# A change to a kernel

A Trainium2 kernel in Tile for eight cores. Each change is traced through the code before it is run; then its result is given, and at the end why.

## The inputs

From the reference program:

~~~python
kernel_name = 'mk_decoder_postln_d1_seqx_r8_ff77a2'
~~~

The reference program's inputs, by name, type and shape, before any split over the cores:

~~~text
x: bfloat16 [128, 64, 128]
ctx_1024: bfloat16 [128, 64, 128]
L0_attn_W_in: bfloat16 [384, 128]
L0_attn_W_out: bfloat16 [128, 128]
L0_attn_ln_g: bfloat16 [128]
L0_attn_ln_b: bfloat16 [128]
L0_xattn_ln1_g: bfloat16 [128]
L0_xattn_ln1_b: bfloat16 [128]
L0_xattn_ln2_g: bfloat16 [128]
L0_xattn_ln2_b: bfloat16 [128]
L0_xattn_Wq: bfloat16 [128, 1024]
L0_xattn_Wkv: bfloat16 [128, 2048]
L0_xattn_Wo: bfloat16 [1024, 128]
L0_ffn_W1: bfloat16 [8, 128, 512]
L0_ffn_b1: bfloat16 [8, 512]
L0_ffn_W2: bfloat16 [8, 512, 128]
L0_ffn_b2: bfloat16 [8, 128]
L0_ffn_Wg: bfloat16 [128, 8]
L0_ffn_bg: bfloat16 [8]
~~~

## The kernel

This version passes the check below.

~~~python
import numpy as np
import ml_dtypes
from concourse import bass, mybir
FP = mybir.dt.float32
BF = mybir.dt.bfloat16
AF = mybir.ActivationFunctionType
ALU = mybir.AluOpType
AX = mybir.AxisListType
LAG = 5
M1 = -1.0
NT = 8
EPS = 1e-5
SAFE = float(2.0 ** 64)
V_ON_DVE = (1, 3)
SPLIT = ((1, 6), (1, 7))
BLOCKS = [(0, 4), (4, 4)]
def input_shard_spec():
    ax = ("core_a", "core_b", "hbm")
    return {"x": (ax, None, None), "ctx_1024": (ax, None, None)}
def kernel(tc, ins, outs):
    with tc.nc.allow_low_precision(reason="bf16 matmul operands"):
        _body(tc, ins, outs)
def _tables():
    inv = 1.0 / 10000.0 ** (np.arange(0, 64, 2, dtype=np.float32) / 64)
    fr = np.arange(64, dtype=np.float32)[:, None] * inv[None, :]
    fr = np.repeat(fr, 2, axis=-1)
    sg = np.tile(np.array([-1.0, 1.0], np.float32), 32)
    cs = np.concatenate([np.cos(fr), np.sin(fr) * sg], axis=1)
    cs = np.concatenate([cs, cs], axis=0)
    blk = np.kron(np.eye(2), np.ones((64, 64)))
    eye = np.eye(128)
    return np.concatenate([eye, 2 * eye, blk, cs], axis=1).astype(ml_dtypes.bfloat16)
def _sel():
    s = np.zeros((16, 16, 128), np.float32)
    for j in range(16):
        s[j, j, :] = 1.0
    return s.reshape(16, 2048).astype(ml_dtypes.bfloat16)
def _body(tc, ins, outs):
    nc = tc.nc
    V, S, G, T = nc.vector, nc.scalar, nc.gpsimd, nc.tensor
    tab_d = nc.inline_tensor(_tables(), name="tab_const")
    sel_d = nc.inline_tensor(_sel(), name="sel_const")
    with (
        tc.sbuf_pool(name="const", bufs=1) as cp,
        tc.sbuf_pool(name="w2", bufs=2) as wp,
        tc.sbuf_pool(name="w3", bufs=3) as wp3,
        tc.sbuf_pool(name="w6", bufs=6) as wp6,
        tc.psum_pool(name="pb", bufs=4) as pb,
        tc.psum_pool(name="pm", bufs=4) as pm,
    ):
        whole = tc.block(schedule_with_timeline_sim=True)
        whole.__enter__()
        xv = ins["x"].rearrange("b s d -> (b s) d").rearrange("(t p) d -> p t d", p=128)
        cv = ins["ctx_1024"].rearrange("b s d -> (b s) d").rearrange("(t p) d -> p t d", p=128)
        X = cp.tile([128, NT, 128], BF, name="X")
        C = cp.tile([128, NT, 128], BF, name="C")
        tab = cp.tile([128, 512], BF, name="tab")
        win = cp.tile([128, 3, 128], BF, name="win")
        vecA = cp.tile([2, 128], BF, name="vecA")
        vecB = cp.tile([4, 128], BF, name="vecB")
        wq = cp.tile([128, 1024], BF, name="wq")
        wkv = cp.tile([128, 2048], BF, name="wkv")
        wout = cp.tile([128, 128], BF, name="wout")
        nc.sync.dma_start(out=X[:, 0:2, :], in_=xv[:, 0:2, :])
        nc.sync.dma_start(out=tab[:], in_=tab_d[:, :])
        nc.sync.dma_start(out=win[:], in_=ins["L0_attn_W_in"].rearrange("(c p) d -> p c d", p=128))
        for i, n in enumerate(["L0_attn_ln_g", "L0_attn_ln_b"]):
            nc.sync.dma_start(out=vecA[i:i + 1, :], in_=ins[n][:].unsqueeze(0))
        nc.sync.dma_start(out=C[:, 0:2, :], in_=cv[:, 0:2, :])
        nc.sync.dma_start(out=wq[:], in_=ins["L0_xattn_Wq"][:, :])
        nc.sync.dma_start(out=wkv[:, 0:1024], in_=ins["L0_xattn_Wkv"][:, 0:1024])
        nc.sync.dma_start(out=wout[:], in_=ins["L0_attn_W_out"][:, :])
        for i, n in enumerate(["L0_xattn_ln1_g", "L0_xattn_ln1_b", "L0_xattn_ln2_g", "L0_xattn_ln2_b"]):
            nc.sync.dma_start(out=vecB[i:i + 1, :], in_=ins[n][:].unsqueeze(0))
        nc.sync.dma_start(out=X[:, 2:4, :], in_=xv[:, 2:4, :])
        nc.sync.dma_start(out=C[:, 2:4, :], in_=cv[:, 2:4, :])
        nc.sync.dma_start(out=wkv[:, 1024:2048], in_=ins["L0_xattn_Wkv"][:, 1024:2048])
        nc.sync.dma_start(out=X[:, 4:8, :], in_=xv[:, 4:8, :])
        nc.sync.dma_start(out=C[:, 4:8, :], in_=cv[:, 4:8, :])
        wo = cp.tile([128, 8, 128], BF, name="wo")
        nc.sync.dma_start(out=wo[:], in_=ins["L0_xattn_Wo"].rearrange("(p c) d -> p c d", c=8))
        wg = cp.tile([128, 8], BF, name="wg")
        nc.sync.dma_start(out=wg[:], in_=ins["L0_ffn_Wg"][:, :])
        bg = cp.tile([128, 8], BF, name="bg")
        nc.sync.dma_start(out=bg[:], in_=ins["L0_ffn_bg"][:].unsqueeze(0).to_broadcast([128, 8]))
        b2 = cp.tile([128, 128], BF, name="b2")
        nc.gpsimd.memset(b2[:], 0.0)
        nc.sync.dma_start(out=b2[0:8, :], in_=ins["L0_ffn_b2"][:, :])
        gTs = {}
        for k in (0, 1, "r"):
            gTs[k] = cp.tile([128, 4, 128], BF, name=f"gT{k}")
            nc.gpsimd.memset(gTs[k][:], 0.0)
        b1r = cp.tile([8, 512], BF, name="b1r")
        nc.sync.dma_start(out=b1r[:], in_=ins["L0_ffn_b1"][:, :])
        w1 = cp.tile([128, 8, 512], BF, name="w1")
        nc.sync.dma_start(out=w1[:], in_=ins["L0_ffn_W1"].rearrange("e d f -> d e f"))
        w2 = cp.tile([128, 8, 4, 128], BF, name="w2")
        nc.sync.dma_start(out=w2[:], in_=ins["L0_ffn_W2"].rearrange("e (p c) d -> p e c d", c=4))
        sel = cp.tile([16, 16, 128], BF, name="sel")
        nc.sync.dma_start(out=sel[:].rearrange("p a b -> p (a b)"), in_=sel_d[:, :])
        idn, idn2, blk = tab[:, 0:128], tab[:, 128:256], tab[:, 256:384]
        cos, sin = tab[:, 384:448], tab[:, 448:512]
        nh = cp.tile([128, 16], FP, name="nh")
        V.memset(nh[:], -0.5)
        ones = cp.tile([128, 128], BF, name="ones")
        V.memset(ones[:], 1.0)
        NV = 8
        Vt = cp.tile([128, NV, 16, 66], BF, name="Vt")
        V.memset(Vt[:, :, :, 64:66], 1.0)
        X2T = cp.tile([128, NT * 128], BF, name="X2T")
        warm = cp.tile([128, 1], FP, name="warm")
        S.activation(warm[:], nh[:, 0:1], AF.Exp)
        def rstd(out, var, n, eps=EPS):
            ve = wp6.tile([128, 16], FP, name="ve")
            V.tensor_scalar(ve[:, 0:n], var, scalar1=eps, scalar2=None, op0=ALU.add)
            G.tensor_tensor(out, ve[:, 0:n], nh[:, 0:n], op=ALU.pow)
        col = cp.tile([128, 6], FP, name="col")
        winT = cp.tile([128, 384], BF, name="winT")
        woutT = cp.tile([128, 128], BF, name="woutT")
        KVT = cp.tile([128, 16, 128], BF, name="KVT")
        X1 = cp.tile([128, NT, 128], BF, name="X1")
        Mt = cp.tile([128, 16, 128], BF, name="Mt")
        def stats(src, n):
            mv = wp6.tile([128, 4, 2], FP, name="mv")
            for i in range(n):
                st = wp6.tile([128, 6], FP, name="st")
                V.bn_stats(st[:], src(i))
                V.bn_aggr(mv[:, i, :], st[:])
            return mv
        def lnapply(eng, out, src, mean, rs):
            eng.tensor_scalar(out, src, scalar1=mean, scalar2=rs, op0=ALU.subtract, op1=ALU.mult)
        def vec_cols(v, i0, n):
            pv = pm.tile([128, 8], BF, name="m")
            T.transpose(pv[:, 0:n], v[:], idn[0:n, 0:n])
            V.tensor_copy(col[:, i0:i0 + n], pv[:, 0:n])
        def win_prep():
            pw = pm.tile([128, 512], BF, name="m")
            for c in range(3):
                T.transpose(pw[:, c * 128:(c + 1) * 128], win[:, c, :], idn)
            V.tensor_copy(winT[:], pw[:, 0:384])
        def wout_prep():
            pw2 = pm.tile([128, 128], BF, name="m")
            T.transpose(pw2[:], wout[:], idn)
            S.copy(woutT[:], pw2[:])
        ops = []
        def us(x):
            return (x - 22.4) / 1.5
        def at(when, fn):
            ops.append((when, len(ops), fn))
        class Rec:
            pass
        def stage1(t0, n, early, plan):
            r = Rec()
            def s_x():
                r.mv = stats(lambda i: X[:, t0 + i, :], n)
                r.rs = wp.tile([128, 2], FP, name="rsx")
                rstd(r.rs[:, 0:n], r.mv[:, 0:n, 1], n)
            def s_c():
                r.mc = stats(lambda i: C[:, t0 + i, :], n)
                r.rc = wp.tile([128, 2], FP, name="rsc")
                rstd(r.rc[:, 0:n], r.mc[:, 0:n, 1], n)
            def s_zx():
                r.z = wp.tile([128, n, 128], BF, name=f"zx{n}")
                for i in range(n):
                    lnapply(V if early else G, r.z[:, i, :], X[:, t0 + i, :], r.mv[:, i, 0:1], r.rs[:, i:i + 1])
            def s_zc():
                r.zc = wp.tile([128, n, 128], BF, name=f"zc{n}")
                for i in range(n):
                    lnapply(V if early else G, r.zc[:, i, :], C[:, t0 + i, :], r.mc[:, i, 0:1], r.rc[:, i:i + 1])
            def s_xt():
                p = pm.tile([128, n, 128], BF, name="m")
                for i in range(n):
                    T.transpose(p[:, i, :], r.z[:, i, :], idn)
                r.xnT = wp.tile([128, n, 128], BF, name=f"xnT{n}")
                S.activation(r.xnT[:], p[:], AF.Identity, scale=col[:, 0:1], bias=col[:, 1:2])
                r.qkv = wp.tile([128, n, 384], BF, name=f"qkv{n}")
                r.ss = wp.tile([128, 2, n], FP, name=f"ss{n}")
                r.rn = wp.tile([128, 2, n], FP, name=f"rn{n}")
            def s_ct():
                pc = pm.tile([128, n, 128], BF, name="m")
                for i in range(n):
                    T.transpose(pc[:, i, :], r.zc[:, i, :], idn)
                S.activation(KVT[:, 2 * t0:2 * t0 + 2 * n, 0:64], pc[:].rearrange("p t (b k) -> p (t b) k", b=2), AF.Identity, scale=col[:, 2:3], bias=col[:, 3:4])
            def s_qkv(i):
                pq = pb.tile([128, 512], FP, name="b")
                T.matmul(pq[:, 0:384], lhsT=r.xnT[:, i, :], rhs=winT[:], start=True, stop=True)
                S.copy(r.qkv[:, i, :], pq[:, 0:384])
            def s_ss(i):
                for j in range(2):
                    sq = wp.tile([128, 128], BF, name="sq")
                    hv = r.qkv[:, i, j * 128:(j + 1) * 128]
                    V.tensor_tensor_reduce(out=sq[:], in0=hv, in1=hv, op0=ALU.mult, op1=ALU.add, scale=1.0, scalar=1e-6, accum_out=r.ss[:, j, i:i + 1])
            def s_rn():
                G.tensor_tensor(r.rn[:].rearrange("p j i -> p (j i)"), r.ss[:].rearrange("p j i -> p (j i)"), nh[:, 0:2 * n], op=ALU.pow)
            def s_rot():
                qk4 = r.qkv[:, :, 0:256].rearrange("p t (q r) -> p t q r", q=2)[:, :, :, 0:64]
                t2 = wp.tile([128, n, 2, 64], BF, name=f"t2{n}")
                E = V
                sn2 = sin.rearrange("p (i two) -> p i two", two=2)
                src = qk4.rearrange("p t q (i two) -> p t q i two", two=2)
                dst = t2[:].rearrange("p t q (i two) -> p t q i two", two=2)
                for o in range(2):
                    E.tensor_tensor(dst[:, :, :, :, o], src[:, :, :, :, 1 - o], sn2[:, :, o].unsqueeze(1).unsqueeze(1).to_broadcast([128, n, 2, 32]), op=ALU.mult)
                E.tensor_tensor(qk4, qk4, cos.unsqueeze(1).unsqueeze(1).to_broadcast([128, n, 2, 64]), op=ALU.mult)
                E.tensor_tensor(qk4, qk4, t2[:], op=ALU.add)
            def s_kv():
                r.kvp = wp.tile([128, n, 128], BF, name=f"kvp{n}")
                for i in range(n):
                    V.scalar_tensor_tensor(r.kvp[:, i, :], in0=r.qkv[:, i, 128:256], scalar=r.rn[:, 1, i:i + 1], in1=r.qkv[:, i, 256:384], op0=ALU.mult, op1=ALU.mult)
            def s_pa():
                r.pa = pm.tile([128, n, 128], FP, name="m")
                T.matmul(r.pa[:].rearrange("p a b -> p (a b)"), lhsT=blk, rhs=r.kvp[:].rearrange("p a b -> p (a b)"), start=True, stop=True)
                r.y = wp.tile([128, n, 128], BF, name=f"y{n}")
                for i in range(n):
                    V.scalar_tensor_tensor(r.y[:, i, :], in0=r.qkv[:, i, 0:128], scalar=r.rn[:, 0, i:i + 1], in1=r.pa[:, i, :], op0=ALU.mult, op1=ALU.mult)
            def s_yt():
                py = pm.tile([128, n, 128], BF, name="m")
                for i in range(n):
                    T.transpose(py[:, i, :], r.y[:, i, :], idn)
                r.yT = wp.tile([128, n, 128], BF, name=f"yT{n}")
                S.copy(r.yT[:], py[:])
            def s_u():
                r.pu = pm.tile([128, n, 128], FP, name="m")
                for i in range(n):
                    T.matmul(r.pu[:, i, :], lhsT=r.yT[:, i, :], rhs=woutT[:], start=True, stop=False)
                    T.matmul(r.pu[:, i, :], lhsT=idn2, rhs=X[:, t0 + i, :], start=False, stop=True)
                r.mu = stats(lambda i: r.pu[:, i, :], n)
                ve2 = wp.tile([128, 2, n], FP, name=f"ve2{n}")
                V.tensor_scalar(ve2[:, 0, :], r.mu[:, 0:n, 1], scalar1=EPS, scalar2=None, op0=ALU.add)
                V.tensor_scalar(ve2[:, 1, :], r.mu[:, 0:n, 1], scalar1=1.0 + EPS, scalar2=EPS * EPS, op0=ALU.mult, op1=ALU.add)
                r.rs2 = wp.tile([128, 2, n], FP, name=f"rs2{n}")
                r.cc = wp.tile([128, n], FP, name=f"cc{n}")
                r.ve2 = ve2
                G.tensor_tensor(r.rs2[:, 1, :], ve2[:, 1, :], nh[:, 0:n], op=ALU.pow)
            def s_zl():
                r.zl = wp.tile([128, n, 128], BF, name=f"zl{n}")
                for i in range(n):
                    lnapply(V, r.zl[:, i, :], r.pu[:, i, :], r.mu[:, i, 0:1], r.rs2[:, 1, i:i + 1])
            def s_lt():
                pl = pm.tile([128, n, 128], BF, name="m")
                for i in range(n):
                    T.transpose(pl[:, i, :], r.zl[:, i, :], idn)
                S.activation(KVT[:, 2 * t0:2 * t0 + 2 * n, 64:128], pl[:].rearrange("p t (b k) -> p (t b) k", b=2), AF.Identity, scale=col[:, 4:5], bias=col[:, 5:6])
            def s_x1():
                G.tensor_tensor(r.rs2[:, 0, :], r.ve2[:, 0, :], nh[:, 0:n], op=ALU.pow)
                G.tensor_tensor(r.cc[:], r.rs2[:, 0, :], r.rs2[:, 1, :], op=ALU.mult)
                G.tensor_tensor(r.cc[:], r.cc[:], r.ve2[:, 1, :], op=ALU.mult)
                for i in range(n):
                    G.tensor_scalar(X1[:, t0 + i, :], r.zl[:, i, :], scalar1=r.cc[:, i:i + 1], scalar2=None, op0=ALU.mult)
            fns = dict(x=s_x, c=s_c, zx=s_zx, zc=s_zc, xt=s_xt, ct=s_ct, q0=lambda: s_qkv(0), q1=lambda: s_qkv(1), s0=lambda: s_ss(0), s1=lambda: s_ss(1),
                       rn=s_rn, rot=s_rot, kv=s_kv, pa=s_pa, yt=s_yt, u=s_u, zl=s_zl, lt=s_lt, x1=s_x1)
            for (when, k) in plan:
                at(when, fns[k])
        qT = cp.tile([128, 8, 128], BF, name="qT")
        kT = cp.tile([128, 8, 128], BF, name="kT")
        def wm_t(src, dst, half):
            p = pm.tile([128, 4, 128], BF, name="m")
            for c in range(4):
                cc = 4 * half + c
                T.transpose(p[:, c, :], src[:, cc * 128:(cc + 1) * 128], idn)
            S.copy(dst[:, 4 * half:4 * half + 4, :], p[:])
        def wm_m(half):
            mv = Mt[:].rearrange("p (c two) d -> p c two d", two=2)
            pe = pb.tile([128, 4, 128], FP, name="b")
            pd = pb.tile([128, 4, 128], FP, name="b")
            for k in range(4):
                c = 4 * half + k
                T.matmul(pe[:, k, :], lhsT=qT[0:64, c, :], rhs=kT[0:64, c, :], start=True, stop=True)
                T.matmul(pd[:, k, :], lhsT=qT[64:128, c, :], rhs=kT[64:128, c, :], start=True, stop=True)
            S.copy(mv[:, 4 * half:4 * half + 4, 0, :], pe[:])
            S.copy(mv[:, 4 * half:4 * half + 4, 1, :], pd[:])
        X2 = cp.tile([128, NT, 128], BF, name="X2")
        gates = cp.tile([128, NT, 8], FP, name="gates")
        acc = cp.tile([128, NT, 128], FP, name="acc")
        tiles = {}
        rall = cp.tile([128, NT, 16], FP, name="rall")
        def a_init(t):
            st = Rec()
            st.QK = wp3.tile([128, 2, 16, 64], BF, name="QK")
            tiles[t] = st
            st.vs = t
            st.kv = KVT[:, 2 * t:2 * t + 2, :]
            st.x1, st.x2, st.x2T = X1[:, t, :], X2[:, t, :], X2T[:, t * 128:(t + 1) * 128]
        def a_qk(t, i):
            st = tiles[t]
            lT = st.kv[:, :, 64:128]
            p = pb.tile([128, 4, 128], FP, name="b")
            for h in range(4):
                T.matmul(p[:, h, :], lhsT=Mt[:, i * 4 + h, :], rhs=lT, start=True, stop=True)
            S.copy(st.QK[:, :, i * 4:i * 4 + 4, :].rearrange("p b h q -> p h b q"), p[:].rearrange("p h (b q) -> p h b q", b=2))
        def a_v(t, i):
            b, n = i // 2, i % 2
            vs = (2 * tiles[t].vs + b) % NV
            p = pb.tile([128, 512], FP, name="b")
            T.matmul(p[:], lhsT=tiles[t].kv[:, b, :], rhs=wkv[:, 1024 + n * 512:1024 + (n + 1) * 512], start=True, stop=True)
            dst = Vt[:, vs, 8 * n:8 * n + 8, 0:64]
            src = p[:].rearrange("p (h d) -> p h d", h=8)
            if i in V_ON_DVE:
                V.tensor_copy(dst, src)
            else:
                S.copy(dst, src)
        def a_max(t, i):
            st = tiles[t]
            if i == 0:
                st.mx = wp3.tile([128, 16], FP, name="mx")
            p = pb.tile([128, 4, 128], FP, name="b")
            for b in range(2):
                for k in range(2):
                    T.matmul(p[:, b * 2 + k, :], lhsT=st.QK[:, b, 4 * i + 2 * k:4 * i + 2 * k + 2, :], rhs=st.kv[:, b, :], start=True, stop=True)
            V.reduce_max(st.mx[:, 4 * i:4 * i + 4], p[:], axis=AX.X)
        def a_maxT(t):
            st = tiles[t]
            nm = wp.tile([128, 16], BF, name="nm")
            V.tensor_scalar(nm[:], st.mx[:], scalar1=-1.0, scalar2=None, op0=ALU.mult)
            p = pm.tile([16, 128], BF, name="m")
            T.transpose(p[:], nm[:], idn)
            st.mT = wp3.tile([16, 128], BF, name="mT")
            V.tensor_copy(st.mT[:], p[:])
        def b_s(t, i, tm=False):
            st = tiles[t]
            if i == 0:
                st.PT = wp.tile([128, 4, 2, 4, 64], BF, name="PT")
                st.On = wp.tile([128, 16, 64], BF, name="On")
            p = pb.tile([128, 2, 4, 64], FP, name="b")
            for b in range(2):
                T.matmul(p[:, b], lhsT=st.kv[:, b, :], rhs=st.QK[:, b, 4 * i:4 * i + 4, :], start=True, stop=not tm)
                if tm:
                    for k in range(2):
                        T.matmul(p[:, b, 2 * k:2 * k + 2, :], lhsT=sel[:, i * 4 + b * 2 + k, :], rhs=st.mT[:], start=False, stop=(k == 1))
            S.activation(st.PT[:, i].rearrange("p b h q -> p (b h q)"), p[:].rearrange("p b h q -> p (b h q)"), AF.Exp, scale=0.125)
        def b_o(t, i0, tm=False):
            st = tiles[t]
            ps = {}
            for i in (i0, i0 + 1):
                ps[i] = pm.tile([128, 4, 66], FP, name="m")
                for h in range(4):
                    for b in range(2):
                        T.matmul(ps[i][64 * b:64 * b + 64, h, 0:65], lhsT=st.PT[:, i, b, h, :], rhs=Vt[:, (2 * st.vs + b) % NV, 4 * i + h, 0:65], start=True, stop=True)
            for i in (i0, i0 + 1):
                r = wp.tile([128, 4], FP, name="r")[:] if tm else rall[:, t, 4 * i:4 * i + 4]
                V.reciprocal(r, ps[i][:, :, 64])
                V.tensor_tensor(st.On[:, 4 * i:4 * i + 4, :], ps[i][:, :, 0:64], r.unsqueeze(2).to_broadcast([128, 4, 64]), op=ALU.mult)
        def c_piece(t, i):
            st = tiles[t]
            if i == 0:
                pt = pm.tile([128, 8, 128], BF, name="m")
                Of = st.On[:].rearrange("p h d -> p (h d)").rearrange("p (j c) -> p c j", c=8)
                for c in range(8):
                    T.transpose(pt[:, c, :], Of[:, c, :], idn)
                st.OT = wp.tile([128, 8, 128], BF, name="OT")
                V.tensor_copy(st.OT[:], pt[:])
            elif i == 1:
                st.pu = pm.tile([128, 128], FP, name="m")
                for c in range(8):
                    T.matmul(st.pu[:], lhsT=st.OT[:, c, :], rhs=wo[:, c, :], start=(c == 0), stop=False)
                T.matmul(st.pu[:], lhsT=idn, rhs=st.x1, start=False, stop=True)
                st.mv = stats(lambda _: st.pu[:], 1)
                st.rs = wp.tile([128, 1], FP, name="rso")
                rstd(st.rs[:], st.mv[:, 0, 1:2], 1)
            elif i == 2:
                lnapply(V, st.x2, st.pu[:], st.mv[:, 0, 0:1], st.rs[:])
            else:
                p2 = pm.tile([128, 128], BF, name="m")
                T.transpose(p2[:], st.x2, idn)
                V.tensor_copy(st.x2T, p2[:])
        views = {}
        for bi, (t0, nb) in enumerate(BLOCKS):
            views[bi] = (X2T[:, t0 * 128:(t0 + nb) * 128], gates[:, t0:t0 + nb, :], acc[:, t0:t0 + nb, :])
        def toks(bi, w):
            return views[bi][0].rearrange("p (j w) -> p w j", w=4)[:, w, :]
        rts = {}
        def r_logits(bi):
            nb = 4
            rt = rts[bi] = Rec()
            pg = pm.tile([128, 4, 8], FP, name="m")
            for w in range(nb):
                T.matmul(pg[:, w, :], lhsT=toks(bi, w), rhs=wg[:], start=True, stop=True)
            lg = rt.lg = wp.tile([128, 4, 8], FP, name="lg")
            V.tensor_tensor(lg[:, 0:nb, :], pg[:, 0:nb, :], bg[:].unsqueeze(1).to_broadcast([128, nb, 8]), op=ALU.add)
            m8 = rt.m8 = wp.tile([128, 4, 8], FP, name="m8")
            for w in range(nb):
                V.max(out=m8[:, w, :], in_=lg[:, w, :])
            df = wp.tile([128, 4], FP, name="df")
            V.tensor_tensor(df[:, 0:nb], m8[:, 0:nb, 0], m8[:, 0:nb, 1], op=ALU.subtract)
            th = rt.th = wp.tile([128, 4], FP, name="th")
            S.activation(th[:, 0:nb], df[:, 0:nb], AF.Tanh, scale=0.5)
        def r_gates(bi):
            nb = 4
            rt = rts[bi]
            lg, m8, th = rt.lg, rt.m8, rt.th
            g2 = wp.tile([128, 4], FP, name="g2")
            V.tensor_scalar(g2[:, 0:nb], th[:, 0:nb], scalar1=-0.5, scalar2=0.5, op0=ALU.mult, op1=ALU.add)
            eq = wp.tile([128, 4, 8], FP, name="eq")
            ge = wp.tile([128, 4, 8], FP, name="ge")
            def bc(ap):
                return ap.unsqueeze(2).to_broadcast([128, nb, 8])
            V.tensor_tensor(eq[:, 0:nb], lg[:, 0:nb], bc(m8[:, 0:nb, 0]), op=ALU.is_equal)
            V.tensor_tensor(ge[:, 0:nb], lg[:, 0:nb], bc(m8[:, 0:nb, 1]), op=ALU.is_ge)
            V.tensor_tensor(eq[:, 0:nb], eq[:, 0:nb], bc(th[:, 0:nb]), op=ALU.mult)
            V.tensor_tensor(eq[:, 0:nb], eq[:, 0:nb], bc(g2[:, 0:nb]), op=ALU.add)
            V.tensor_tensor(views[bi][1], eq[:, 0:nb], ge[:, 0:nb], op=ALU.mult)
            gb = rt.gb = wp.tile([128, 4, 8], BF, name="gb")
            V.tensor_copy(gb[:, 0:nb], views[bi][1])
        def r_gt(bi):
            nb = 4
            rt = rts[bi]
            gb = rt.gb
            pgt = pm.tile([8, 4, 128], BF, name="m")
            for w in range(nb):
                T.transpose(pgt[:, w, :], gb[:, w, :], idn)
            rt.gT = gTs[bi]
            V.tensor_copy(rt.gT[0:8], pgt[:])
        def r_acc(bi):
            nb = 4
            gT = rts[bi].gT
            pz = pm.tile([128, 4, 128], FP, name="m")
            for w in range(nb):
                T.matmul(pz[:, w, :], lhsT=gT[:, w, :], rhs=b2[:], start=True, stop=False)
                T.matmul(pz[:, w, :], lhsT=toks(bi, w), rhs=idn, start=False, stop=True)
            V.tensor_copy(views[bi][2], pz[:, 0:nb])
        hs = {}
        def f_h(bi, e, c):
            t0, nb = BLOCKS[bi]
            n = nb * 128
            if c == 0 and (bi, e) not in hs:
                hs[bi, e] = wp3.tile([128, 4, 512], BF, name="hT")
            w1e = w1[:, e, :].rearrange("p (j c) -> p c j", c=4)
            p = pb.tile([128, 512], FP, name="b")
            T.matmul(p[:, 0:n], lhsT=w1e[:, c, :], rhs=X2T[:, t0 * 128:t0 * 128 + n], start=True, stop=True)
            S.activation(hs[bi, e][:, c, 0:n], p[:, 0:n], AF.Gelu, bias=b1c[:, c, e:e + 1])
        def f_half(e, c, half):
            t0, nb = BLOCKS[1]
            if (c, half) == (0, 0):
                hs[1, e] = wp3.tile([128, 4, 512], BF, name="hT")
            p = pb.tile([128, 512], FP, name="b")
            xs = X2T[:, t0 * 128:(t0 + nb) * 128].rearrange("p (j w) -> p j w", w=4)[:, :, 2 * half:2 * half + 2]
            T.matmul(p[:, 0:256], lhsT=w1[:, e, :].rearrange("p (j c) -> p c j", c=4)[:, c, :], rhs=xs, start=True, stop=True)
            S.activation(hs[1, e][:, c, 256 * half:256 * half + 256], p[:, 0:256], AF.Gelu, bias=b1c[:, c, e:e + 1])
        def f_y(bi, e, w):
            t0, nb = BLOCKS[bi]
            n = nb * 128
            py = pm.tile([128, 1, 128], FP, name="m")
            hv = hs[bi, e][:, :, 0:n].rearrange("p c (j w) -> p c w j", w=nb)
            if (bi, e) in SPLIT:
                hv = hs[bi, e][:].rearrange("p c (a j w) -> p c a w j", a=2, w=2)[:, :, w // 2]
            for c in range(4):
                T.matmul(py[:, 0, :], lhsT=hv[:, c, w % 2 if (bi, e) in SPLIT else w, :], rhs=w2[:, e, c, :], start=(c == 0), stop=(c == 3))
            t = t0 + w
            V.scalar_tensor_tensor(acc[:, t, :], in0=py[:, 0, :], scalar=gates[:, t, e:e + 1], in1=acc[:, t, :], op0=ALU.mult, op1=ALU.add)
        of = outs[0].rearrange("(r b) s d -> r (b s) d", r=8)
        fin = {}
        def f_stat(t):
            fin[t] = stats(lambda i: acc[:, t, :], 1)
        def f_norm(bi, w0, n):
            t0, nb = BLOCKS[bi]
            rs = wp3.tile([128, 4], FP, name="rsf")
            ve = wp6.tile([128, 16], FP, name="ve")
            for i in range(n):
                V.tensor_scalar(ve[:, i:i + 1], fin[t0 + w0 + i][:, 0, 1:2], scalar1=EPS, scalar2=None, op0=ALU.add)
            G.tensor_tensor(rs[:, 0:n], ve[:, 0:n], nh[:, 0:n], op=ALU.pow)
            X3 = cp.tile([128, n, 128], BF, name=f"X3_{bi}_{w0}")
            for i in range(n):
                t = t0 + w0 + i
                lnapply(V, X3[:, i, :], acc[:, t, :], fin[t][:, 0, 0:1], rs[:, i:i + 1])
            every = cp.tile([128, 8, n, 128], BF, name=f"every{bi}_{w0}")
            with tc.collective(replica_groups=[list(range(8))], shared_outs=[every[:]], sems=1) as cc:
                (recv,) = cc.sems
                inc = cc.remote_dma_broadcast_einops(every[:], X3[:], remote_sem=recv, repeat="R p t f -> S p R t f")
                cc.wait_inc(recv, inc, acquire=[every[:]])
            dst = of[:, t0 * 128:(t0 + nb) * 128, :].rearrange("r (p w) d -> p r w d", w=nb)[:, :, w0:w0 + n, :].rearrange("p r w d -> p r (w d)")
            nc.sync.dma_start(out=dst, in_=every[:].rearrange("p r w d -> p r (w d)"))
        epsc = cp.tile([128, 1], FP, name="epsc")
        V.memset(epsc[:], EPS)
        tl = Rec()
        tl.mv, tl.rs, tl.x3, tl.ev = {}, {}, {}, {}
        def t_table():
            tl.warm = cp.tile([128, 1], FP, name="warm2")
            S.activation(tl.warm[:], hs[1, 7][:, 3, 0:1], AF.Sqrt, scale=0.0, bias=epsc[:])
        def t_stat(w0):
            t0 = BLOCKS[1][0]
            tl.mv[w0] = stats(lambda i: acc[:, t0 + w0 + i, :], 2)
        def t_rs(w0):
            mv = tl.mv[w0]
            tl.rs[w0] = rs = wp.tile([128, 4], FP, name="rst")
            if w0 == 0:
                rstd(rs[:, 0:2], mv[:, 0:2, 1], 2)
                return
            sd = wp.tile([128, 2], FP, name="sd")
            S.activation(sd[:], mv[:, 0:2, 1], AF.Sqrt, bias=epsc[:])
            V.reciprocal(rs[:, 0:2], sd[:])
        def t_apply(w0):
            t0 = BLOCKS[1][0]
            mv, rs = tl.mv[w0], tl.rs[w0]
            tl.x3[w0] = X3 = cp.tile([128, 2, 128], BF, name=f"X3_t{w0}")
            lnapply(V, X3[:, 0, :], acc[:, t0 + w0, :], mv[:, 0, 0:1], rs[:, 0:1])
            lnapply(V, X3[:, 1, :], acc[:, t0 + w0 + 1, :], mv[:, 1, 0:1], rs[:, 1:2])
        def t_send():
            t0, nb = BLOCKS[1]
            ev = [cp.tile([128, 8, 2, 128], BF, name=f"every_t{w0}") for w0 in (0, 2)]
            with tc.collective(replica_groups=[list(range(8))], shared_outs=[e[:] for e in ev], sems=2) as cc:
                incs = [cc.remote_dma_broadcast_einops(ev[k][:], tl.x3[2 * k][:], remote_sem=cc.sems[k], repeat="R p t f -> S p R t f") for k in range(2)]
                for k in range(2):
                    cc.wait_inc(cc.sems[k], incs[k], acquire=[ev[k][:]])
            for k in range(2):
                dst = of[:, t0 * 128:(t0 + nb) * 128, :].rearrange("r (p w) d -> p r w d", w=nb)[:, :, 2 * k:2 * k + 2, :].rearrange("p r w d -> p r (w d)")
                nc.sync.dma_start(out=dst, in_=ev[k][:].rearrange("p r w d -> p r (w d)"))
        b1c = cp.tile([128, 4, 8], FP, name="b1c")
        def bias1():
            p = pm.tile([128, 4, 8], BF, name="m")
            b1v = b1r[:].rearrange("e (p c) -> e c p", c=4)
            for c in range(4):
                T.transpose(p[:, c, :], b1v[:, c, :], idn[0:8, 0:8])
            V.tensor_copy(b1c[:], p[:])
        flag = Rec()
        def f_flag():
            ra = rall[:].rearrange("p t h -> p (t h)")
            ex = wp.tile([128, 2], FP, name="ex")
            V.reduce_max(ex[:, 0:1], ra, axis=AX.X)
            V.tensor_reduce(ex[:, 1:2], ra, axis=AX.X, op=ALU.min)
            bad = wp.tile([128, 2], BF, name="bad")
            V.tensor_scalar(bad[:, 0:1], ex[:, 0:1], scalar1=SAFE, scalar2=None, op0=ALU.is_gt)
            V.tensor_scalar(bad[:, 1:2], ex[:, 1:2], scalar1=1.0 / SAFE, scalar2=None, op0=ALU.is_lt)
            pf = pm.tile([1, 2], FP, name="m")
            T.matmul(pf[:], lhsT=ones[:, 0:1], rhs=bad[:], start=True, stop=True)
            fl = cp.tile([1, 2], FP, name="fl")
            V.tensor_copy(fl[:], pf[:])
            flag.t = cp.tile([1, 1], mybir.dt.int32, name="fli")
            V.tensor_tensor(flag.t[:], fl[:, 0:1], fl[:, 1:2], op=ALU.add)
        def f_flag_load():
            flag.v = nc.values_load(flag.t[:], min_val=0, max_val=256)
        def f_redo(pending):
            with tc.If(flag.v != 0):
                with tc.For_i(0, NT) as j:
                    a_init(0)
                    st = tiles[0]
                    kvl = wp.tile([128, 2, 128], BF, name="kvl")
                    xl = wp.tile([128, 3, 128], BF, name="xl")
                    V.tensor_copy(kvl[:], KVT[:, bass.ds(j * 2, 2), :])
                    V.tensor_copy(xl[:, 0:1, :], X1[:, bass.ds(j, 1), :])
                    st.kv = kvl[:]
                    st.x1, st.x2, st.x2T = xl[:, 0, :], xl[:, 1, :], xl[:, 2, :]
                    for i in range(4):
                        a_qk(0, i)
                        a_v(0, i)
                        a_max(0, i)
                    a_maxT(0)
                    for i in range(4):
                        b_s(0, i, True)
                    b_o(0, 0, True)
                    b_o(0, 2, True)
                    for i in range(4):
                        c_piece(0, i)
                    V.tensor_copy(X2[:, bass.ds(j, 1), :], xl[:, 1:2, :])
                    V.tensor_copy(X2T[:, bass.ds(j * 128, 128)], xl[:, 2, :])
                with tc.For_i(0, 2) as j:
                    xt = wp.tile([128, 512], BF, name="xt")
                    gl = wp.tile([128, 4, 8], FP, name="gl")
                    al = wp.tile([128, 4, 128], FP, name="al")
                    V.tensor_copy(xt[:], X2T[:, bass.ds(j * 512, 512)])
                    views["r"] = (xt[:], gl[:], al[:])
                    for fn in (r_logits, r_gates, r_gt, r_acc):
                        fn("r")
                    V.tensor_copy(gates[:, bass.ds(j * 4, 4), :], gl[:])
                    V.tensor_copy(acc[:, bass.ds(j * 4, 4), :], al[:])
                gm = wp.tile([128, 4, 8], FP, name="gm")
                V.tensor_copy(gm[:], gates[:, 0:4, :])
                for (e, w) in pending:
                    V.memset(gm[:, w, e:e + 1], 0.0)
                h6, h7 = hs[0, 6], hs[0, 7]
                with tc.For_i(0, 8) as j:
                    w1l = wp.tile([128, 512], BF, name="w1l")
                    w2l = wp.tile([128, 4, 128], BF, name="w2l")
                    bl = wp.tile([128, 4, 1], FP, name="bl")
                    gl = wp.tile([128, 4, 1], FP, name="gl1")
                    V.tensor_copy(h6[:], h7[:])
                    V.tensor_copy(w1l[:].unsqueeze(1), w1[:, bass.ds(j, 1), :])
                    V.tensor_copy(w2l[:].unsqueeze(1), w2[:, bass.ds(j, 1), :, :])
                    V.tensor_copy(bl[:], b1c[:, :, bass.ds(j, 1)])
                    V.tensor_copy(gl[:], gm[:, :, bass.ds(j, 1)])
                    for c in range(4):
                        p = pb.tile([128, 512], FP, name="b")
                        T.matmul(p[:], lhsT=w1l[:].rearrange("p (j c) -> p c j", c=4)[:, c, :], rhs=X2T[:, 0:512], start=True, stop=True)
                        S.activation(h7[:, c, :], p[:], AF.Gelu, bias=bl[:, c, :])
                    hv = h7[:].rearrange("p c (j w) -> p c w j", w=4)
                    for w in range(4):
                        py = pm.tile([128, 1, 128], FP, name="m")
                        for c in range(4):
                            T.matmul(py[:, 0, :], lhsT=hv[:, c, w, :], rhs=w2l[:, c, :], start=(c == 0), stop=(c == 3))
                        V.scalar_tensor_tensor(acc[:, w, :], in0=py[:, 0, :], scalar=gl[:, w, :], in1=acc[:, w, :], op0=ALU.mult, op1=ALU.add)
                S.activation(warm[:], nh[:, 0:1], AF.Gelu)
        ET = mybir.EngineType
        LB = 1
        at(us(11.8), win_prep)
        at(us(12.0), lambda: vec_cols(vecA, 0, 2))
        at(us(14.8), lambda: wm_t(wq, qT, 0))
        at(us(15.0), lambda: wm_t(wq, qT, 1))
        at(us(15.6), lambda: wm_t(wkv, kT, 0))
        at(us(15.9), wout_prep)
        at(us(16.0), lambda: vec_cols(vecB, 2, 4))
        at(us(16.1), lambda: wm_t(wkv, kT, 1))
        at(us(17.4), lambda: wm_m(0))
        at(us(18.2), lambda: wm_m(1))
        chain = [(11.0, "x"), (12.2, "zx"), (12.5, "xt"), (13.3, "q0"), (13.4, "c"), (14.1, "s0"), (14.5, "rn"), (14.6, "rot"), (15.3, "kv"), (15.7, "pa"),
                 (15.8, "zc"), (16.3, "yt"), (16.5, "ct"), (16.9, "u"), (18.5, "zl"), (18.9, "lt"), (26.0, "x1")]
        stage1(0, 1, True, [(us(w), k) for (w, k) in chain])
        stage1(1, 1, True, [(us(w + (0.4 if k == "x" else 0.9)), k) for (w, k) in chain])
        pair = [(0, "x"), (1.5, "zx"), (1.9, "c"), (4, "xt"), (4.2, "zc"), (5, "q0"), (6, "q1"), (6.9, "s0"), (7.4, "s1"), (7.45, "rn"), (8.2, "rot"),
                (7.3, "ct"), (9.2, "kv"), (10, "pa"), (11.1, "yt"), (12.2, "u"), (13.7, "zl"), (14.4, "lt"), (17.5, "x1")]
        stage1(2, 2, False, [(-5 + 0.65 * w, k) for (w, k) in pair])
        stage1(4, 2, False, [(-0.8 + w, k) for (w, k) in pair])
        stage1(6, 2, False, [(7.2 + w, k) for (w, k) in pair])
        for t in range(NT):
            off = dict(zip((0, 1), (-1.2, -0.6))).get(t, 0)
            at(4 * t + off - 0.01, lambda t=t: a_init(t))
            for i in range(4):
                n = 4 * t + i + off
                at(n + 0.2, lambda t=t, i=i: a_qk(t, i))
                at(n + 0.6, lambda t=t, i=i: a_v(t, i))
                m = n + 4 * LB
                at(m + 0.4, lambda t=t, i=i: b_s(t, i))
                if i % 2:
                    at(m + 2.1, lambda t=t, i=i: b_o(t, i - 1))
            m = 4 * (t + LB)
            at(m + 6.7, lambda t=t: c_piece(t, 0))
            at(m + 8.7, lambda t=t: c_piece(t, 1))
            at(m + 10.7, lambda t=t: c_piece(t, 2))
            at(m + 11.7, lambda t=t: c_piece(t, 3))
        at(20.8, bias1)
        n = 4 * (NT + LB) - 0.05
        TFLAG, TIF = n + 6, n + 32 * 0.13 * 4 - 0.002
        ffn = {}
        def at2(when, fn, tag):
            ffn[fn] = tag
            at(when, fn)
        for bi, m in ((0, 4 * (4 + LB) + 9.4), (1, n + 10.4)):
            for d, fn in ((0, r_logits), (1, r_gates), (2.2, r_gt), (3.2, r_acc)):
                at(m + d * 0.8, lambda fn=fn, bi=bi: fn(bi))
        for bi, (t0, nb) in enumerate(BLOCKS):
            dt = 0.13 * nb
            for e in range(8):
                for c in range(4):
                    if (bi, e) in SPLIT:
                        ns = n - (4 * (e - 6) + c) * dt
                        for half in range(2):
                            k = ns + (4 * half + 2 * (e - 6) + 0.5 * c) * dt
                            at(k, lambda e=e, c=c, half=half: f_half(e, c, half))
                            if c // 2 == half:
                                at(ns + (4 * half + 2 * (e - 6) + 2 + 0.5 * (c % 2) + 1) * dt + 0.01, lambda bi=bi, e=e, c=c: f_y(bi, e, c))
                    else:
                        at(n, lambda bi=bi, e=e, c=c: f_h(bi, e, c))
                    if c < nb and (bi, e) not in SPLIT:
                        at2(n + LAG * dt + 0.01, lambda bi=bi, e=e, c=c: f_y(bi, e, c), (e, c) if bi == 0 else None)
                    n += dt
            m = n + (LAG - 4) * dt
            if bi == 0:
                for w0 in range(0, nb, 2):
                    at(m + (w0 + 1) * dt + 0.015, lambda bi=bi, w0=w0: (f_stat(BLOCKS[bi][0] + w0), f_stat(BLOCKS[bi][0] + w0 + 1)))
                    at(m + (w0 + 1) * dt + 0.016, lambda bi=bi, w0=w0: f_norm(bi, w0, 2))
        at(n + 0.001, t_table)
        m = n - 4 * dt + 5 * dt
        for k, (d, fn) in enumerate(((-2, lambda: t_stat(0)), (-2, lambda: t_rs(0)), (-1.5, lambda: t_apply(0)), (2, lambda: t_stat(2)), (2, lambda: t_rs(2)), (2, lambda: t_apply(2)), (2, t_send))):
            at(m + d * dt + 0.001 * k + 0.03, fn)
        at(TFLAG, f_flag)
        at(TIF - 0.2, f_flag_load)
        ops.sort(key=lambda o: (o[0], o[1]))
        pending = [ffn[fn] for (when, _, fn) in ops if when > TIF and ffn.get(fn)]
        assert all(e >= 6 for (e, w) in pending)
        at(TIF, lambda: f_redo(pending))
        ops.sort(key=lambda o: (o[0], o[1]))
        for (when, _, fn) in ops:
            if when < TIF:
                fn()
        whole.__exit__(None, None, None)
        for (when, _, fn) in ops:
            if when >= TIF:
                fn()
~~~

## The check

Each version is built for the chip and then run in the instruction-level simulator with its race detector on. The run must end, and the outputs must be finite and agree with the reference within bounds. A version can fail by a data race, a semaphore race, a deadlock, NaN or inf, wrong values, a read of memory that it has not written, or a refusal by the build. The simulator fills memory that was never written with NaN and refuses most reads of bytes that still belong to an earlier tile. Tile gives a tile its slot at its first write; tiles of one tag take their slots in the order in which the code first writes them, while other ready work may be reordered; a deadlock over slots is found when the kernel is built. The race detector takes semaphore waits and drains, with what follows from them, as order. Queue order serves between TensorE's matmuls and transposes, except in the row-tile case below; on another engine it does not order a compute instruction's write after an earlier compute instruction's read, whatever the distance. It also counts as data races, when nothing orders them, two engines on one PSUM bank and 32-partition quadrant, reads included; two matmuls from different row tiles of one tiling mode into one bank and quadrant; and two Pool instructions in which different Q7 cores both read or both write the same 16 partitions, the cores being counted from each operand's start partition. A wait on an engine's compute instruction covers its earlier compute instructions. Most reads of SBUF or PSUM bytes last written under another tensor's name are refused, padding included.

## Change 1, to the kernel above

~~~diff
--- before.py
+++ after.py
@@ -606,7 +606,7 @@
         stage1(1, 1, True, [(us(w + (0.4 if k == "x" else 0.9)), k) for (w, k) in chain])
         pair = [(0, "x"), (1.5, "zx"), (1.9, "c"), (4, "xt"), (4.2, "zc"), (5, "q0"), (6, "q1"), (6.9, "s0"), (7.4, "s1"), (7.45, "rn"), (8.2, "rot"),
                 (7.3, "ct"), (9.2, "kv"), (10, "pa"), (11.1, "yt"), (12.2, "u"), (13.7, "zl"), (14.4, "lt"), (17.5, "x1")]
-        stage1(2, 2, False, [(-5 + 0.65 * w, k) for (w, k) in pair])
+        stage1(2, 2, False, [(-5 + (0.65 * w if k not in ("q0", "q1") else 6), k) for (w, k) in pair])
         stage1(4, 2, False, [(-0.8 + w, k) for (w, k) in pair])
         stage1(6, 2, False, [(7.2 + w, k) for (w, k) in pair])
         for t in range(NT):
~~~

### Trace

1. The diff has one hunk. It alters the plan given to `stage1(2, 2, False, ...)`: keys `q0` and `q1` now get the fixed time -5 + 6 = 1.0, and every other key keeps -5 + 0.65*w. The calls concerned are `s_qkv(0)` and `s_qkv(1)` for token tiles 2 and 3. The buffers touched are one PSUM tile of tag `b` per call, the reads `r.xnT` (`xnT2`) and `winT`, and the written tile `r.qkv` (tag `qkv2`, shape [128, 2, 384] bf16, pool `wp` with 2 slots).

2. Times for this stage, worked from `pair`. Before: x -5, zx -4.025, c -3.765, xt -2.4, zc -2.27, q0 -1.75, q1 -1.1, s0 -0.515, ct -0.255, s1 -0.19, rn -0.1575, rot 0.33, kv 0.98, pa 1.5, yt 2.215, u 2.93. After: only q0 and q1 change, both to 1.0. The list is sorted by `ops.sort(key=lambda o: (o[0], o[1]))`, then each `fn()` is called in that order. So the new order is xt, zc, s0, ct, s1, rn, rot, kv, q0, q1, pa. All these times are below `TIF`, so all are emitted inside the `whole` block.

3. Does Python itself stop on a missing attribute? `s_xt` at -2.4 runs `r.qkv = wp.tile([128, n, 384], BF, name=f"qkv{n}")` and also makes `r.ss` and `r.rn`. The tile object exists when `s_ss(0)` runs at -0.515, so no attribute is missing. That line is only a tile() call and writes nothing.

4. Who writes `r.qkv` before `s_ss(0)` reads it? The reading line is `hv = r.qkv[:, i, j * 128:(j + 1) * 128]`, passed as `in0=hv, in1=hv` to `V.tensor_tensor_reduce`. For i = 0, j = 0 it reads columns 0 to 127 of row 0; for j = 1, columns 128 to 255. The writers of `r.qkv` are `S.copy(r.qkv[:, i, :], pq[:, 0:384])` in `s_qkv`, now at 1.0, and the in-place lines of `s_rot`, at 0.33. Both are emitted after -0.515, so no earlier write exists.

5. Could an earlier owner of the tag supply the bytes? The single-tile stages use `qkv1` as name, since n = 1. The stage for tiles 4 and 5 has `q0` at -0.8 + 5 = 4.2, and the one for 6 and 7 at 12.2. `stage1(2, ...)` is the first user of `qkv2`, and each stage makes its own tile anyway. Nothing has written these bytes under this name.

6. Could the scheduler move `s_qkv` ahead of `s_ss`? Dependencies come from the traced order. With the read traced first and the copy later, the copy is a write after a read, so it has to follow the read. The scheduling simulation of `whole` cannot turn that edge round, and no edge makes `s_ss` wait for `s_qkv`.

7. The readers after that have the same fault. `s_rn` takes a power of `r.ss` built from unwritten bytes; `s_rot` reads `qk4` and writes `t2`; then its in-place multiply reads and writes `qk4`. `s_kv` at 0.98 reads columns 128 to 383, of which 256 to 383 have no writer at all yet. Had the read gone through, memory never written holds NaN, which would enter `r.ss`, `r.rn` and `r.kvp`, and on to `X1` and `KVT`. Those are later than the first read.

8. Does the late `s_qkv` cause a slot cycle? `pq` takes a slot of tag `b` and is released by its `S.copy`. `r.xnT` of tag `xnT2` is read later but its next two users have two slots. The `pm` tiles of `pa` and `yt` do not depend on the moved copy beyond a normal wait. No cycle is visible there. With `qkv2`, the first write is now the `qk4` multiply of `s_rot`, after the reads in `s_ss`, so the tile has no slot of its own when it is first read.

9. Weighing: the read of `r.qkv` in `s_ss(0)` before any write is certain on every schedule, and it precedes any NaN downstream or any wrong value from a q left unrotated. It could be reported at the build or in the simulator, but either way it is a read of memory never written. The forecast is failure by that read.

Verdict before the run: it reads memory that it has not written, or goes out of bounds (chance of passing: 2 in 100).

### Result

The version read memory that it had not written, or went out of bounds.

~~~text
concourse.bass_interp.WorkerFailure: Worker process crashed during simulation: 1 (exit code 1), 2 (exit code 1), 3 (exit code 1), 4 (exit code 1), 5 (exit code 1), 7 (exit code 1), 8 (exit code 1)
Worker 1 raised RuntimeError: Attempt to read data for sbuf tensor qkv2_413 (id: 108) accessed memory that's uninitialized
(The other workers' errors are in this exception's `raised`, and on stderr.)
~~~

## Trying a fix

Step 4 of the trace found this fault. The message's `qkv2_413` (id 108), reported by worker 1, is a tile of tag `qkv2`, here `r.qkv`. The `s0` read at -0.515 precedes `q0` at 1.0. Readers `s0` to `kv` must follow the moved copies.

~~~diff
--- before.py
+++ after.py
@@ -607,5 +607,5 @@
         pair = [(0, "x"), (1.5, "zx"), (1.9, "c"), (4, "xt"), (4.2, "zc"), (5, "q0"), (6, "q1"), (6.9, "s0"), (7.4, "s1"), (7.45, "rn"), (8.2, "rot"),
                 (7.3, "ct"), (9.2, "kv"), (10, "pa"), (11.1, "yt"), (12.2, "u"), (13.7, "zl"), (14.4, "lt"), (17.5, "x1")]
-        stage1(2, 2, False, [(-5 + (0.65 * w if k not in ("q0", "q1") else 6), k) for (w, k) in pair])
+        stage1(2, 2, False, [(-5 + (0.65 * w if k not in ("q0", "q1", "s0", "s1", "rn", "rot", "kv") else 6), k) for (w, k) in pair])
         stage1(4, 2, False, [(-0.8 + w, k) for (w, k) in pair])
         stage1(6, 2, False, [(7.2 + w, k) for (w, k) in pair])
~~~

All seven keys get 1.0, and the second sort key keeps the order of `pair`: q0, q1, s0, s1, rn, rot, kv, with pa still at 1.5. Every `qkv2` byte is written before it is read. `xnT2` is next written at 3.2, and `lt` at 4.36 stays ahead of `a_qk(2, 0)` at 8.2. The remaining risk is a slot cycle among the four `b` or `m` slots; each `b` tile is released within its own function, so that is unlikely. Chance of passing: 94 in 100.

The patched version passed the check.

The run confirms the cure on the simulator, and the patched version was not run on a chip. Each copy of `r.qkv` is again traced before its readers. `q0` and `q1` keep the change's 1.0. Given up is the early place of `s0`, `s1`, `rn` and `rot`, from -0.515 to 0.33 before. All seven keys now share 1.0, only 0.5 ahead of `pa`, and rely on the order of `pair`.

## Why change 1 failed

The check's rule decides the case: most reads of memory that the version has not written fail, and the read of `r.qkv` by `V.tensor_tensor_reduce` in `s_ss` is one of them. Tile draws dependencies from the order of the code, so a read traced before its writer waits for nothing. Before the change, `q0` at -1.75 and `q1` at -1.1 came ahead of `s0` at -0.515. By the code a chip would be harmed too: norms and key-value products would come from stale SBUF bytes (not run).

The trace in hindsight. Step 4 decided it, with the order listed in step 2. The recounted times hold.

Step 7's "256 to 383 have no writer at all yet" is true at 0.98, as the copies come at 1.0. Columns 192 to 255 have none yet either, since `qk4` in `s_rot` covers only columns 0 to 63 and 128 to 191. Step 5's conclusion holds: `qkv1` is another tag and the other `qkv2` stages come later.

Step 6 rested on dependencies following the traced order, which both results agree with. Step 9 left open whether the build or the simulator reports the read; the result settles that it was the simulator.

Step 8 names no cycle, and none was reported. Its words on `xnT2` are loose: three stages share two slots, so the third waits for the first, whose last reader at 1.0 still comes well before the third's `xt` at 11.2. Its last sentence, that the tile has no slot when it is first read, did not stop the build: the version was built, and the simulator reports the read by the tile's own name. Neither point changes the verdict.

To carry over. When a change moves scheduled pieces by their time keys, sort the new times and confirm that each piece still comes after the pieces that write the bytes it is meant to read, here `s_ss` after `s_qkv`. A later writer may rightly come after a reader, as `s_rot`, which also writes `r.qkv`, comes after `s_ss`.
